# A change to a kernel

A Trainium2 kernel in raw Bass. Each change is traced through the code before it is run; then its result is given, and at the end why.

## The inputs

From the reference program:

~~~python
kernel_name = 'mk_audio_tower_d1_tok_audfeat512_r4_236433'
~~~

The reference program's inputs, by name, type and shape:

~~~text
x: float32 [16, 64, 750]
L0_tok_w1: float32 [202, 808]
L0_tok_b1: float32 [808]
L0_tok_w2: float32 [808, 128]
L0_tok_b2: float32 [128]
L0_attn_W_qkv: float32 [128, 1536]
L0_attn_W_out: float32 [512, 128]
L0_attn_b_out: float32 [128]
L0_ffn_Wr: float32 [128, 8]
L0_ffn_W1: float32 [8, 128, 512]
L0_ffn_b1: float32 [8, 512]
L0_ffn_W2: float32 [8, 512, 128]
L0_ffn_b2: float32 [8, 128]
~~~

## The kernel

This version passes the check below. Parts that the changes do not touch are left out, as marked.

~~~python
import math
from contextlib import ExitStack
import numpy as np
import concourse.bass as bass
from concourse import mybir
ds = bass.ds
class Tally:
    def __init__(self, sem):
        self.sem, self.base, self.k = sem, 0, 0
    def up(self, n=1):
        self.k += n
        return self.base + self.k
    def now(self):
        return self.base + self.k
    def enter(self, i, start, per):
        self.start, self.per, self.outer = start, per, self.base + self.k
        self.base, self.k = self.outer + (i - start) * per, 0
    def leave(self, trips):
        assert self.k == self.per, (self.k, self.per)
        self.base, self.k = self.outer + trips * self.per, 0
class Counts:
    def __init__(self, sems):
        self.t = {n: Tally(s) for n, s in sems.items()}
    def up(self, name, n=1):
        return self.t[name].up(n)
    def job(self, s):
        return s, self.t[f"slot{s}"].up()
    def enter(self, i, start, per):
        self.loop = per
        for n, k in per.items():
            self.t[n].enter(i, start, k)
    def leave(self, trips):
        for n in self.loop:
            self.t[n].leave(trips)
PLAN = [("score", 4), ("turn", 0), ("out", 1), ("turn", 1), ("relu", 2), ("score", 5), ("mix", 0),
# ... lines 36 to 41 left out
NO_JOB = ("mix", "relu", "relu next", "columns", "real imaginary", "magnitudes", "half phases",
          "every hidden")
BEFORE = ("hid", "emb", "col1", "qk", "v", "next", "relu next")
AFTER = (("out", 1), ("col2", 0), ("logit", 0))
FIRST = [("first", 0), ("first", 3), ("first", 2), ("first", 1), ("magnitudes", 2), ("emb", 0)]
START = [("columns", 3), ("half phases", 1), ("col1", 0), ("real imaginary", 3), ("qk", 0),
# ... lines 48 to 50 left out
END = [("out", 1), ("every hidden", 0), ("col2", 0), ("logit", 0)]
STEPS = [("residual", 1), ("second norm", 0), ("largest", 2), ("thresholds", 2), ("largest", 3), ("settle", 2),
         ("thresholds", 3), ("largest", 0), ("settle", 3), ("thresholds", 0),
         ("largest", 1), ("settle", 0), ("thresholds", 1), ("residual", 0), ("settle", 1), ("first norm", 0)]
STEPS_BEFORE = tuple((s, d) for s in ("largest", "thresholds", "settle") for d in (0, 1))
STEPS_AFTER = (("residual", 1), "second norm")
def steps(skip=()):
    return [(step, n) for step, n in STEPS
            if not (skip and (AFTER[0] in skip and (step in STEPS_AFTER or (step, n) in STEPS_AFTER)
                              or "next" in skip and (step, n) in STEPS_BEFORE
                              or "emb" in skip and step == "first norm"))]
def walk(c, plan, skip=()):
    at = 0
    for kind, n in plan:
        job = None
# ... lines 66 to 75 left out
def per_round(rounds):
    n = {f"slot{s}": 0 for s in range(4)}
    at = 0
    for kind, k in PLAN:
        if kind not in NO_JOB:
            n[f"slot{at % 3}"] += rounds
            at += 1
        elif kind == "mix" and k % 4 == 0:
            n["slot3"] += rounds
    return n
def audio_tower(nc, x, tok_w1, tok_b1, tok_w2, tok_b2, w_qkv, w_out, b_out, w_r, e_w1, e_b1, e_w2, e_b2,
                cos_c, sin_c, out):
    f32, bf16, i32 = mybir.dt.float32, mybir.dt.bfloat16, mybir.dt.int32
    ALU, ACT, AX = mybir.AluOpType, mybir.ActivationFunctionType, mybir.AxisListType
    RMAX, RADD = bass.bass_isa.ReduceOp.max, bass.bass_isa.ReduceOp.add
    P = 128
    B, CH, T = x.shape
    PATCH = 200
    S = -(-T // PATCH)
    BINS = PATCH // 2 + 1
    HALF = PATCH // 2
    HID = tok_w1.shape[1]
    D = tok_w2.shape[1]
    MT = HID // P
    MR = HID - MT * P
    DH = 64
    HALVES = ((0, MR), (DH, DH + MR))
    ROWS = B * CH
    PARTS = ROWS * S // 1024
    NTOK = ROWS * S
    NT = NTOK // P
    G = NTOK // 512
    SEQ = NTOK // B
    HEADS = 8
    INNER = HEADS * DH
    E = w_r.shape[1]
    F = e_w1.shape[2]
    GE = E - 1
    CAP = min(1024, NTOK)
    CT = CAP // P
    EPS = 1e-5
    TINY = 1e-36
    SIGN, PI_BITS = -2147483648, 0x40490FDB
    LOWEST = -3.0e38
    rows2 = nc.dram_tensor("rows2", (NTOK, D), f32, kind="Internal").ap()
    plane = [nc.dram_tensor(f"plane{e}", (NTOK, D), f32, kind="Internal").ap() for e in range(GE)]
    ctx = ExitStack()
    with ctx:
        def sb(name, shape, dt=f32):
            return ctx.enter_context(nc.sbuf_tensor(name, shape, dt))
# ... lines 126 to 190 left out
        NS = 8
# ... lines 192 to 226 left out
        JB = 8
        BITS = 30
# ... lines 229 to 252 left out
        lo_hot = cut([P, NT, P], bf16)
        hi_hot = cut([P, NT, CT])
        hi_val = cut([P, NT, 5, CT], bf16)
        parts = cut([P, 5, CT])
        lo_f = cut([P, E, NT])
        lo_e = cut([P, NT])
        iota_b = cut([P, P], bf16)
        hi_f = cut([P, E, NT])
        slot_f = sb("slot_f", [P, CT])
        slot_w = cut([P, E, CT])
        slot_i = cut([P, E, CT], i32)
        NZ = 2
        z = [cut([P, NT, D]) for i in range(NZ)]
        every_y = z[1]
        every_w = cut([P, NT])
        eh = cut([P, F // P, CAP])
        vh = [hid, cut([P, F // P, 512])]
        cut = back(NTOK)
# ... lines 271 to 278 left out
        ew1 = [cut([P, F]) for i in range(2)]
        ew2 = [cut([P, F // P, D]) for i in range(2)]
        eb1 = [cut([P, F // P]) for i in range(2)]
        eb2 = [cut([P, D]) for i in range(2)]
        gather_at = [cut([P, CT], i32) for i in range(2)]
        add_at = [cut([P, CT], i32) for i in range(2)]
        xg = [cut([P, CT, D]) for i in range(2)]
        xg_t = cut([P, CAP])
        cut = back()
        y = [cut([P, CT, D]) for i in range(2)]
        ps = [ctx.enter_context(nc.psum_tensor(f"ps{i}", [P, 1024], f32)) for i in range(4)]
        names = ["slot0", "slot1", "slot2", "slot3",
                 "full0", "full1", "full2", "full3",
                 "free0", "free1", "free2", "free3",
                 "held", "pool_held",
                 "x_in", "zero_ok", "basis_in", "w1_in", "tok_w_in", "att_w_in", "const", "fold", "fold_used",
                 "re_ok", "im_ok", "sq_ok", "msq_ok",
                 "mag_ok", "ratio_ok", "atan_ok", "feat_ok", "ve_ok", "rstd_ok", "xn_ok",
                 "xn2_ok", "relu_ok", "tau_ok", "more_ok", "eights_ok", "csum_ok", "cand_ok", "thr_ok", "anymore_ok", "rows_out",
                 "mx_in", "mx_ok", "ex_in", "ex_ok", "sm_in", "sm_ok", "pr_ok", "round_ok",
                 "rest_ok", "vals_ok", "cnt_in", "rk_in", "hot_ok", "hot_quarter",
                 "slots_ok", "ew_in0", "ew_in1", "xg_in0", "xg_in1", "xg_used", "y_ok", "out_half", "y_out0", "y_out1",
                 "y_free", "ew_used", "hid_zero", "plane0_in", "planes_in", "acc", "issued",
                 "every_w_in", "b2_ok", "every_y_ok", "every_ok", "z_in0", "z_used",
                 "zq_in0", "zq_in1", "zq_in2", "zq_in3", "out_ok"]
        sems = {n: None if n.startswith("slot") and n[4:].isdigit() else ctx.enter_context(nc.semaphore(n))
                for n in names}
        block = ctx.enter_context(nc.Block())
        def layernorm(v, c, tiles, to, between):
            v.drain()
            for j in range(4):
                v.bn_stats(stats[:, j, :], tiles[:, j, :])
            v.drain()
            for j in range(4):
                v.bn_aggr(mv[:, j, :], stats[:, j, :])
            v.drain()
            v.tensor_scalar(var_eps[:, :], mv[:, :, 1], EPS, None, ALU.add).then_inc(sems["ve_ok"], 1)
            between()
            v.wait_ge(sems["rstd_ok"], c.up("rstd_ok"))
            for j in range(4):
                last = v.tensor_scalar(to[:, j, :], tiles[:, j, :], mv[:, j, 0:1], rstd[:, j:j + 1],
                                       ALU.subtract, ALU.mult)
            return last
        @block.sync
        def _(sp):
            c = Counts(sems)
            for n in ("free0", "free1", "free2", "free3", "fold_used", "rows_out"):
                sp.sem_inc(sems[n], 1)
            xr = x.rearrange("b c t -> (b c) t")
            def part_in(i):
                sp.wait_ge(sems["fold_used"], i + 1)
                sp.dma_start(x_cur[:, :, 0:T], xr[i * (2 * P):(i + 1) * (2 * P), :].rearrange("(t p) n -> p t n", p=P))\
                    .then_inc(sems["x_in"], 16)
# ... lines 332 to 357 left out
            sp.wait_ge(sems["plane0_in"], 32)
            for e in range(1, GE):
                sp.dma_start(plane[e][:, :], plane[0][:, :]).then_inc(sems["planes_in"], 16)
            def rows_out(t):
                sp.wait_ge(sems["xn2_ok"], c.up("xn2_ok"))
                sp.dma_start(rows2[ds(t * 512, 512), :].rearrange("(j p) d -> p j d", p=P),
                             xn2[:, :, :]).then_inc(sems["rows_out"], 16)
# ... lines 365 to 376 left out
            def weights_in(e):
                p = e % 2
                sp.wait_ge(sems["ew_used"], e + 1)
                sp.dma_start(ew1[p][:, :], e_w1[e, :, :]).then_inc(sems[f"ew_in{p}"], 16)
                sp.dma_start(ew2[p][:, :, :], e_w2[e, :, :].rearrange("(k f) d -> f k d", f=P))\
                    .then_inc(sems[f"ew_in{p}"], 16)
                sp.dma_start(eb1[p][:, :], e_b1[e, :].rearrange("(k f) -> f k", f=P),
                             allow_slow_non_contiguous=True).then_inc(sems[f"ew_in{p}"], 16)
                sp.dma_start(eb2[p][:, :], e_b2[e, :].partition_broadcast(P)).then_inc(sems[f"ew_in{p}"], 16)
            def scattered(e):
                sp.wait_ge(sems[f"y_out{e % 2}"], (e // 2 + 1) * (16 * CT))
            for e in range(2):
                weights_in(e)
            for e in range(2, GE):
                weights_in(e)
            for e in range(GE - 2, GE):
                scattered(e)
                if e < GE - 1:
                    sp.dma_start(z[0][:, :, :], plane[e].rearrange("(p j) d -> p j d", p=P)).then_inc(sems["z_in0"], 16)
            last = plane[GE - 1].rearrange("(p j) d -> p j d", p=P)
            for q in range(4):
                rows = slice(q * NT // 4, (q + 1) * NT // 4)
# ... lines 399 to 405 left out
        def _(g):
# ... lines 407 to 425 left out
            def power():
                g.wait_ge(sems["ve_ok"], c.up("ve_ok"))
                g.tensor_tensor(rstd[:, :], var_eps[:, :], minus_half[:, :], ALU.pow)\
                    .then_inc(sems["rstd_ok"], 1)
            def anymore(d):
                g.wait_ge(sems["more_ok"], c.up("more_ok"))
                g.sem_inc(sems["pool_held"], 1)
                g.tensor_reduce(more_all[0:1, d, :], more[:, d, :], AX.C, ALU.max)\
                    .then_inc(sems["anymore_ok"], 1)
            def attention_round(skip=()):
                for step, n in steps(skip):
                    if step in ("first norm", "second norm"):
                        power()
                    elif step == "thresholds":
                        anymore(n)
# ... lines 441 to 455 left out
            for n in range(3):
                g.tensor_copy(vb2_part[n][:, :], left[:, :])
                g.drain()
                if n < 2:
                    g.tensor_tensor(vb2_left[:, :], left[:, :], vb2_part[n][:, :], ALU.subtract)
                    left = vb2_left
                    g.drain()
            g.tensor_tensor(vb2_sum[:, :], vb2_part[0][:, :], ident[0:3, 0:1].to_broadcast([3, D]), ALU.mult)
            for n in range(1, 3):
                g.tensor_tensor(vb2_part[n][:, :], vb2_part[n][:, :], ident[0:3, n:n + 1].to_broadcast([3, D]), ALU.mult)
                g.drain()
                g.tensor_tensor(vb2_sum[:, :], vb2_sum[:, :], vb2_part[n][:, :], ALU.add)
# ... lines 468 to 472 left out
            g.wait_ge(sems["mx_in"], 1)
            g.partition_all_reduce(all_max[:, :], lg_max[:, :], P, RMAX).then_inc(sems["mx_ok"], 1)
            g.wait_ge(sems["sm_in"], 1)
            g.partition_all_reduce(all_sum[:, :], ex_sum[:, :], P, RADD).then_inc(sems["sm_ok"], 1)
            g.wait_ge(sems["ex_ok"], 1)
            g.tensor_copy(vals[:, :, :, 0], iota_r[:, 0:NT].unsqueeze(1).to_broadcast([P, E, NT]))
            g.tensor_copy(vals[:, :, :, 1], iota_p[:, :].unsqueeze(1).to_broadcast([P, E, NT]))
            g.wait_ge(sems["round_ok"], 1)
            g.tensor_tensor(rest[:, :, :], pr[:, :, :], vals[:, :, :, 2], ALU.subtract).then_inc(sems["rest_ok"], 1)
            g.wait_ge(sems["round_ok"], 2)
            g.tensor_tensor(vals[:, :, :, 4], rest[:, :, :], vals[:, :, :, 3], ALU.subtract)
            g.drain()
            g.engine_nop().then_inc(sems["vals_ok"], 1)
            g.wait_ge(sems["rows_out"], 16 * G + 1)
            def gather(e, p, half=range(CT)):
                g.wait_ge(sems["slots_ok"], e + 1)
                g.wait_ge(sems["xg_used"], e + 1)
                g.sem_inc(sems["pool_held"], 1)
                for s in half:
                    g.indirect_dma_start(xg[p][:, s, :], None, rows2[:, :],
                                         bass.IndirectOffsetOnAxis(ap=gather_at[p][:, s:s + 1], axis=0))\
                        .then_inc(sems[f"xg_in{p}"], 16)
            def scatter(e):
                p = e % 2
                g.wait_ge(sems["y_ok"], e * 2 + 1)
                g.sem_inc(sems["pool_held"], 1)
                for s in range(CT):
                    if s == CT // 2:
                        if e:
                            g.wait_ge(sems[f"y_out{1 - p}"], ((e - 1) // 2 + 1) * (16 * CT))
                            g.sem_inc(sems["y_free"], 1)
                        if 0 < e < GE - 1:
                            if e == 1:
                                g.wait_ge(sems["every_ok"], 1)
                                g.sem_inc(sems["pool_held"], 1)
                            else:
                                g.wait_ge(sems["acc"], (e - 1) * 16)
                                g.sem_inc(sems["pool_held"], 1)
                            g.dma_start(h[:, :, :].rearrange("p j d -> p (j d)"),
                                        plane[e - 1].rearrange("(p j) d -> p (j d)", p=P), accum_op=ALU.add,
                                        max_dma_last_dim=8192).then_inc(sems["acc"], 16)
                        g.wait_ge(sems["y_ok"], e * 2 + 2)
                        g.sem_inc(sems["pool_held"], 1)
                    g.indirect_dma_start(plane[e][:, :], bass.IndirectOffsetOnAxis(ap=add_at[p][:, s:s + 1], axis=0),
                                         y[p][:, s, :], None).then_inc(sems[f"y_out{p}"], 16)
            g.sem_inc(sems["y_free"], 2)
            for e in range(4):
                gather(e, e % 2)
            g.wait_ge(sems["planes_in"], 16 * (GE - 1))
            for e in range(GE - 4):
                scatter(e)
                gather(e + 4, e % 2)
            for e in range(GE - 4, GE):
                scatter(e)
            g.engine_nop().then_inc(sems["issued"], 1)
        @block.scalar
        def _(a):
            c = Counts(sems)
            a.dma_start(cosb[:, :], cos_c).then_inc(sems["basis_in"], 16)
            a.dma_start(sinb[:, :], sin_c).then_inc(sems["basis_in"], 16)
            def filled(job):
                a.wait_ge(sems[f"full{job[0]}"], job[1])
            def empty(job, dst, cols, func=ACT.Copy, **kw):
                filled(job)
                s = job[0]
                a.activation(dst, ps[s][:, 0:cols], func, **kw).then_inc(sems[f"free{s}"], 1)
            def every_gelu(i, part, job):
                filled(job)
                s = job[0]
                for q in range(2):
                    m = part * 2 + q
                    last = a.activation(vh[i % 2][:, m, :], ps[s][:, q * 512:(q + 1) * 512], ACT.Gelu,
                                        bias=vb1[:, m:m + 1])
                last.then_inc(sems[f"free{s}"], 1)
            def columns(i):
                for s, (k, dst) in enumerate(((BINS, even_t), (HALF - 1, odd_t))):
                    filled(c.job(s))
                    for t in range(2):
                        last = a.activation(
                            dst[:, t * 512:(t + 1) * 512].rearrange("k (r s) -> k s r", s=S),
                            ps[s][0:k, t * 512:(t + 1) * 512].rearrange("k (s r) -> k s r", s=S), ACT.Copy)
                    last.then_inc(sems[f"free{s}"], 1)
            def real_imaginary(i):
                if i > 1:
                    a.wait_ge(sems["ratio_ok"], i - 1)
                filled(c.job(2))
                a.activation(re[i % 2][:, :], ps[2][0:BINS, :], ACT.Copy)
                a.drain().then_inc(sems["re_ok"], 1)
                filled(c.job(3))
                a.activation(im[i % 2][:, :], ps[3][0:BINS, :], ACT.Identity, bias=zero[0:BINS, :])
                a.drain().then_inc(sems["im_ok"], 1)
                a.activation(re_sq[:, :], ps[2][0:BINS, :], ACT.Square).then_inc(sems["free2"], 1)
                a.activation(im_sq[:, :], ps[3][0:BINS, :], ACT.Square).then_inc(sems["free3"], 1)
                a.drain().then_inc(sems["sq_ok"], 1)
            def magnitudes(i):
                a.wait_ge(sems["msq_ok"], i + 1)
                a.activation(f_mag[:, i * 1024:(i + 1) * 1024], mag_sq[:, :], ACT.Sqrt).then_inc(sems["mag_ok"], 1)
            def half_phases(i):
                a.wait_ge(sems["ratio_ok"], i + 1)
                for t in (2 * i, 2 * i + 1):
                    a.activation(f_ang[:, t * 512:(t + 1) * 512], f_ang[:, t * 512:(t + 1) * 512], ACT.Arctan)\
                        .then_inc(sems["atan_ok"], 1)
# ... lines 575 to 586 left out
            def attention_round(t, p, plan=PLAN, skip=()):
                for kind, n, job in walk(c, plan, skip):
                    if kind in ("first", "hid"):
                        filled(job)
                        for m in range(2 * n, min(2 * n + 2, MT)):
                            last = a.activation(hid[:, m, :], ps[job[0]][:, m % 2 * 512:(m % 2 + 1) * 512],
                                                ACT.Gelu, bias=b1c[:, m:m + 1])
                        if 2 * n == MT:
                            for r0, r1 in HALVES:
                                last = a.activation(hid_r[r0:r1, :], ps[job[0]][r0:r1, 0:256],
                                                    ACT.Gelu, bias=b1c[r0:r1, MT:MT + 1])
                        last.then_inc(sems[f"free{job[0]}"], 1)
                    elif kind == "emb":
                        filled(job)
                        a.activation(emb[:, :].rearrange("p (b n) -> p b n", b=2),
                                     ps[job[0]][:, :].rearrange("p (b n) -> p b n", b=2)[:, :, 0:2 * D], ACT.Copy)\
                            .then_inc(sems[f"free{job[0]}"], 1)
                    elif kind == "out":
                        empty(job, att[n][:, :], 2 * D)
                    elif kind == "logit":
                        filled(job)
                        a.activation(lg[:, :, ds((t - 1) * 4, 4)].rearrange("p e j -> p j e"),
                                     ps[job[0]][:, 0:4 * E].rearrange("p (j e) -> p j e", e=E), ACT.Copy)\
                            .then_inc(sems[f"free{job[0]}"], 1)
                    elif kind == "columns":
# ... lines 612 to 614 left out
                    elif kind == "magnitudes":
                        magnitudes(n)
                    elif kind == "half phases":
                        half_phases(n)
                    elif kind == "every hidden":
# ... lines 620 to 632 left out
                    elif kind in ("relu", "relu next"):
                        a.wait_ge(sems["tau_ok"], (t + 1 if kind == "relu next" else t) * 4 + (n // 2 + 1))
                        for r in range(4):
                            a.activation(prob[n % 2][:, r, :], sc[n][:, r, :], ACT.Relu,
# ... lines 637 to 656 left out
            def halved(n, part, ok):
                a.wait_ge(sems[ok], 1)
                a.activation(half16[:, :, :], part[:, :, :], ACT.Copy)
                a.drain()
                a.activation(vals[:, :, :, 2 + n], half16[:, :, :], ACT.Copy)
                a.drain().then_inc(sems["round_ok"], 1)
            def every_out(i):
                empty(c.job(2), every_y[:, i * 4:(i + 1) * 4, :].rearrange("p j d -> p (j d)"), 512)
# ... lines 665 to 689 left out
            def expert_columns():
                empty(c.job(2), xg_t[:, :], 1024)
            def expert_gelus(n, p):
                a.wait_ge(sems[f"ew_in{p}"], (n + 1) * 64)
                for m in range(F // P):
                    empty(c.job(m % 2), eh[:, m, :], 1024, ACT.Gelu, bias=eb1[p][:, m:m + 1])
# ... lines 696 to 709 left out
        def _(t_):
            c = Counts(sems)
            mm = nc.tensor.matmul
            def slot(job):
                c.hidden.pop(job[0], None)
                t_.wait_ge(sems[f"free{job[0]}"], job[1])
                return ps[job[0]]
            def emptied(job):
                t_.wait_ge(sems[f"free{job[0]}"], job[1] + 1)
            def done(job, ins):
                ins.then_inc(sems[f"full{job[0]}"], 1)
# ... lines 721 to 740 left out
            def every_hidden(i, part, job=None):
                job = job or c.job((2 if i == 1 else 3) if part == 0 else (1 if i else 3))
                c.every[i, part] = job
                o = slot(job)
                for q in range(2):
                    m = part * 2 + q
                    last = mm(o[:, q * 512:(q + 1) * 512], vw1[:, m * P:(m + 1) * P],
                              x2_all[:, i * 512:(i + 1) * 512], start=True, stop=True)
                done(job, last)
            def every_out(i, half):
                if half == 0:
                    if i == 0:
# ... lines 753 to 905 left out
            def total(n, masks):
                job = c.job(0)
                o = slot(job)
                for k, mask in enumerate(masks):
                    t_.wait_ge(sems["cnt_in"], n + (k + 1))
                    rows = o[:, k * E * JB:(k + 1) * E * JB].rearrange("p (r j) -> p r j", j=JB)
                    for j in range(0, NT, JB):
                        last = mm(rows, ones[:, :], mask[:, :, j:j + JB], start=(j == 0), stop=(j + JB == NT))
                done(job, last)
            every_hidden(0, 1)
# ... lines 916 to 945 left out
            def ranks(n, m):
                t_.wait_ge(sems["rk_in"], n + 1)
                job = c.job(0)
                o = slot(job)
                if m is eq:
                    rows = o[:, E * NT:E * (NT + JB)].rearrange("p (r j) -> p r j", j=JB)
                    for j in range(0, NT, JB):
                        mm(rows, ones[:, :], gt[:, :, j:j + JB], start=(j == 0), stop=(j + JB == NT))
                mm(o[:, 0:E * NT], not_before[:, :], m[:, :, :].rearrange("p e j -> p (e j)"), start=True, stop=True)
                done(job, mm(o[:, 512:512 + E * NT], ones[:, :], m[:, :, :].rearrange("p e j -> p (e j)"),
                             start=True, stop=True))
            ranks(0, eq)
# ... lines 958 to 962 left out
            def expert_slots(e, quarters=None):
                if quarters is None:
                    t_.wait_ge(sems["hot_ok"], e + 1)
                job = c.job(3)
                o = slot(job)
                for j in range(NT):
                    if quarters is not None and j % (NT // 4) == 0:
                        t_.wait_ge(sems["hot_quarter"], quarters + j // (NT // 4) + 1)
                    last = mm(o[:, 0:5 * CT], lo_hot[:, j, :], hi_val[:, j, :, :].rearrange("p v s -> p (v s)"),
                              start=(j == 0), stop=(j == NT - 1))
                done(job, last)
            def expert_columns(n, p):
                t_.wait_ge(sems[f"xg_in{p}"], (n + 1) * (16 * CT))
                job = c.job(2)
                o = slot(job)
                for s in range(CT):
                    last = nc.tensor.transpose(o[:, s * P:(s + 1) * P], xg[p][:, s, :], ident[:, :])
                done(job, last)
                return job
            def columns_used(job):
                emptied(job)
                t_.sem_inc(sems["xg_used"], 1)
            def expert_hidden(n, p, ahead=None, behind=1):
                t_.wait_ge(sems[f"ew_in{p}"], (n + 1) * 64)
                jobs = []
                for m in range(F // P):
                    jobs.append(c.job(m % 2))
                    o = slot(jobs[-1])
                    for q in range(CAP // 512):
                        last = mm(o[:, q * 512:(q + 1) * 512], ew1[p][:, m * P:(m + 1) * P],
                                  xg_t[:, q * 512:(q + 1) * 512], start=True, stop=True)
                    done(jobs[-1], last)
                    if m == behind and ahead is not None:
                        expert_slots(ahead)
                return jobs
            def expert_out(p, hidden):
                for job in hidden:
                    emptied(job)
                job = c.job(3)
                o = slot(job)
                for s in range(CT):
                    for k in range(F // P):
                        last = mm(o[:, s * D:(s + 1) * D], eh[:, k, s * P:(s + 1) * P], ew2[p][:, k, :],
                                  start=(k == 0), stop=(k == F // P - 1))
                    if s + 1 == CT // 2:
                        last.then_inc(sems["out_half"], 1)
                done(job, last)
            expert_slots(0, quarters=0)
            every_out(4, 1)
            every_hidden(6, 0)
            expert_slots(1, quarters=4)
            every_hidden(6, 1)
            every_out(5, 0)
            every_out(5, 1)
            columns_used(expert_columns(0, 0))
            hidden = expert_hidden(0, 0, 2, behind=0)
            columns = expert_columns(0, 1)
            every_hidden(7, 0)
            every_hidden(7, 1)
            every_out(6, 0)
            expert_slots(3)
            every_out(6, 1)
            columns_used(columns)
            expert_out(0, hidden)
            every_out(7, 0)
            every_out(7, 1)
            for e in range(1, GE):
                hidden = expert_hidden(e // 2, e % 2, e + 3 if e + 3 < GE else None)
                if e + 1 < GE:
                    columns_used(expert_columns((e + 1) // 2, (e + 1) % 2))
                expert_out(e % 2, hidden)
        @block.vector
        def _(v):
            c = Counts(sems)
            def filled(job):
                v.wait_ge(sems[f"full{job[0]}"], job[1])
                return ps[job[0]]
            def emptied(job):
                v.wait_ge(sems[f"free{job[0]}"], job[1] + 1)
            def free(job, ins):
                ins.then_inc(sems[f"free{job[0]}"], 1)
            v.sem_inc(sems["ew_used"], 2)
            v.wait_ge(sems["const"], 1)
            v.memset(x_cur[:, :, T:S * PATCH], 0.0)
            v.memset(go_w[:, :], 0.0)
            v.memset(zero[:, :], 0.0)
            v.memset(hid_r[:, :], 1.0)
            v.drain().then_inc(sems["zero_ok"], 1)
            def fold(i):
                xv = x_cur[:, :, :].rearrange("p t (s n) -> p (t s) n", n=PATCH)
                if i:
                    for s in range(2):
                        v.wait_ge(sems[f"full{s}"], i)
                v.wait_ge(sems["x_in"], (i + 1) * 16)
                v.tensor_copy(even[:, :, 0:BINS:HALF], xv[:, :, 0:BINS:HALF])
                v.tensor_tensor(even[:, :, 1:HALF], xv[:, :, 1:HALF], xv[:, :, PATCH - 1:HALF:-1], ALU.add)\
                    .then_inc(sems["fold"], 1)
                v.tensor_tensor(odd[:, :, :], xv[:, :, 1:HALF], xv[:, :, PATCH - 1:HALF:-1], ALU.subtract)\
                    .then_inc(sems["fold"], 1)
                v.drain().then_inc(sems["fold_used"], 1)
            def features(groups):
                for t in groups:
                    v.wait_ge(sems["atan_ok"], t + 1)
                    fa = f_ang[:, t * 512:(t + 1) * 512]
                    v.scalar_tensor_tensor(fa, fa, 2.0, f_cor[t // 2][:, t % 2 * 512:(t % 2 + 1) * 512],
                                           ALU.mult, ALU.add).then_inc(sems["feat_ok"], 1)
            def squares(i):
                r, m = re[i % 2], im[i % 2]
# ... lines 1071 to 1074 left out
                v.wait_ge(sems["re_ok"], i + 1)
                v.scalar_tensor_tensor(f_cor[i], r[:, :], 0.0, pi_im[:, :], ALU.is_lt, ALU.mult)
                v.wait_ge(sems["sq_ok"], i + 1)
                if i:
# ... lines 1079 to 1081 left out
            def ratios(i):
                part = slice(i * 1024, (i + 1) * 1024)
                r, m = re[i % 2], im[i % 2]
                v.wait_ge(sems["mag_ok"], i + 1)
                v.scalar_tensor_tensor(den[:, :].bitcast(i32), r[:, :].bitcast(i32), SIGN,
                                       f_mag[:, part].bitcast(i32), ALU.bitwise_and, ALU.bitwise_or)
                v.drain()
                v.tensor_tensor(den[:, :], den[:, :], r[:, :], ALU.add)
                v.drain()
                v.reciprocal(den[:, :], den[:, :])
                v.drain()
                v.tensor_tensor(f_ang[:, part], m[:, :], den[:, :], ALU.mult).then_inc(sems["ratio_ok"], 1)
            def largest(d, jobs, heads=(0, 1)):
                for u in heads:
                    emptied(jobs[u])
                v.sem_inc(sems["held"], 1)
                if 0 in heads:
                    v.drain()
                for r in range(4 * heads[0], 4 * heads[-1] + 4):
                    v.max(top[d % 2][:, r, 0:8], sc[2 * d + r // 4][:, r % 4, :])
            ahead = []
            def thresholds(d):
# ... lines 1104 to 1110 left out
                v.tensor_tensor_scan(csum[:, :, :].rearrange("p r n -> p (r n)"),
                                     seg16[:, :, :].rearrange("p r n -> p (r n)"),
                                     top[d % 2][:, :, :].rearrange("p r n -> p (r n)"), 0.0, ALU.mult, ALU.add)
                v.drain()
                v.scalar_tensor_tensor(cand[:, :, :], csum[:, :, :], -1.0, inv16[:, :, :], ALU.add, ALU.mult)
                v.drain()
                v.tensor_reduce(tau[:, d, :], cand[:, :, :], AX.X, ALU.max)
                v.drain()
                v.scalar_tensor_tensor(above[:, :], top[d % 2][:, :, 15], 1.0, tau[:, d, :], ALU.mult, ALU.is_gt,
                                       accum_out=more[:, d, :])
                v.drain().then_inc(sems["more_ok"], 1)
            def laced_thresholds(d, after, job):
# ... lines 1123 to 1133 left out
                v.tensor_tensor_scan(csum[:, :, :].rearrange("p r n -> p (r n)"),
                                     seg16[:, :, :].rearrange("p r n -> p (r n)"),
                                     top[d % 2][:, :, :].rearrange("p r n -> p (r n)"), 0.0, ALU.mult, ALU.add)\
                    .then_inc(sems["csum_ok"], 1)
                v.max(top[after % 2][:, 1, 0:8], sc[2 * after][:, 1, :])
# ... lines 1139 to 1183 left out
            def go_on():
                return v.value_load(go[0:1, 0:1], min_val=0, max_val=1) > 0
            def rest_of_refinement(d):
                newton(d)
                with v.If(go_on()):
                    newton(d)
                    with v.If(go_on()):
                        with v.Fori(0, 24):
                            with v.If(go_on()):
                                newton(d)
                            v.drain()
                        v.drain()
                v.drain()
            settled = Tally(None)
            def settle(d, more_follow):
# ... lines 1199 to 1212 left out
                nc.switch_bb(f"settled{n}")
                v.tensor_scalar(minus_tau[:, d, :], tau[:, d, :], -1.0, None, ALU.mult).then_inc(sems["tau_ok"], 1)
            def attention_round(t, skip=(), last=False):
                jobs = {(k, n): job for k, n, job in walk(c, PLAN, skip)}
# ... lines 1217 to 1220 left out
                def pair(n):
                    kind, u = ("next", 2 * n) if n < 2 else ("score", 2 * n)
                    return [jobs[kind, u], jobs[kind, u + 1]]
# ... lines 1224 to 1241 left out
            def residual(job, t, b):
                emptied(job)
                tiles = h[:, ds(t * 4 + 2 * b, 2), :]
                v.tensor_tensor(tiles, tiles, att[b][:, :].rearrange("p (j d) -> p j d", d=D), ALU.add)
            def first_norm(job, t):
                tiles = emb[:, :].rearrange("p (j d) -> p j d", d=D)
                emptied(job)
                v.sem_inc(sems["held"], 1)
                def kept():
                    v.tensor_tensor(h[:, ds(t * 4, 4), :], tiles, bob[:, :].unsqueeze(1).to_broadcast([P, 4, D]), ALU.add)
                layernorm(v, c, tiles, xn, kept).then_inc(sems["xn_ok"], 1)
            def second_norm(t, between):
                v.wait_ge(sems["rows_out"], t * 16 + 1)
                v.sem_inc(sems["held"], 1)
                layernorm(v, c, h[:, ds(t * 4, 4), :], xn2, between).then_inc(sems["xn2_ok"], 1)
# ... lines 1257 to 1330 left out
            def over_tokens(m):
                return m[:, :].unsqueeze(2).to_broadcast([P, E, NT])
            def flat(m):
                return m[:, :, :].rearrange("p e j -> p (e j)")
# ... lines 1335 to 1342 left out
            v.drain()
            v.tensor_tensor(pr[:, :, :], pr[:, :, :], over_tokens(all_sum), ALU.mult).then_inc(sems["pr_ok"], 1)
            def add_up(counts, rows):
                v.tensor_reduce(counts, ps[0][:, 0:rows * JB].rearrange("p (r j) -> p r j", j=JB), AX.X, ALU.add)\
                    .then_inc(sems["free0"], 1)
            def two_bits():
                v.drain()
                for k in range(3):
                    v.tensor_tensor(met[k][:, :, :], pr[:, :, :],
                                    nexts[:, k + 1, :].bitcast(f32).unsqueeze(2).to_broadcast([P, E, NT]), ALU.is_ge)\
                        .then_inc(sems["cnt_in"], 1)
                v.tensor_tensor(outcome[:, :, :, :], nexts[:, :, :].unsqueeze(1).to_broadcast([P, 4, 4, E]),
                                steps4[:, :, :].unsqueeze(2).to_broadcast([P, 4, 4, E]), ALU.bitwise_or)
                v.drain()
                v.tensor_copy(chosen[:, :, 0, :], outcome[:, :, 0, :])
# ... lines 1358 to 1361 left out
                v.scalar_tensor_tensor(chosen[:, :, 1:4, :].bitcast(f32).rearrange("p m n e -> p m (n e)"),
                                       c24[:, :, :].rearrange("p n e -> p (n e)").unsqueeze(1).to_broadcast([P, 4, 3 * E]),
                                       float(CAP), outcome[:, :, 1:4, :].bitcast(f32).rearrange("p m n e -> p m (n e)"),
                                       ALU.is_ge, ALU.mult)
                v.drain()
                v.tensor_reduce(nexts[:, :, :].bitcast(f32), chosen[:, :, :, :].bitcast(f32)
# ... lines 1368 to 1373 left out
            v.drain()
            thr_b = nexts[:, 0, :].bitcast(f32).unsqueeze(2).to_broadcast([P, E, NT])
            v.tensor_tensor(gt[:, :, :], pr[:, :, :], thr_b, ALU.is_gt)
            v.tensor_tensor(eq[:, :, :], pr[:, :, :], thr_b, ALU.is_equal)
            def ranks(mask):
                v.drain().then_inc(sems["rk_in"], 1)
                filled(c.job(0))
                if mask is eq:
                    v.tensor_reduce(above_thr[:, :], ps[0][:, E * NT:E * (NT + JB)].rearrange("p (r j) -> p r j", j=JB),
                                    AX.X, ALU.add)
                v.tensor_tensor_scan(flat(rank), flat(seg32), ps[0][:, 512:512 + E * NT], 0.0, ALU.mult, ALU.add)
                v.drain()
                if mask is eq:
                    v.tensor_scalar(wanted[:, :], above_thr[:, :], -1.0, float(CAP), ALU.mult, ALU.add)
                v.tensor_tensor(flat(rank), flat(rank), ps[0][:, 0:E * NT], ALU.add).then_inc(sems["free0"], 1)
                v.drain()
            ranks(eq)
            v.tensor_tensor(first[:, :, :], rank[:, :, :], over_tokens(wanted), ALU.is_lt)
            v.drain()
            v.tensor_tensor(eq[:, :, :], eq[:, :, :], first[:, :, :], ALU.mult)
            v.drain()
            v.tensor_tensor(sel[:, :, :], eq[:, :, :], gt[:, :, :], ALU.add)
# ... lines 1396 to 1401 left out
            v.tensor_copy(lo_f[:, :, :], lo_i[:, :, :])
            v.scalar_tensor_tensor(hi_f[:, :, :], hi_i[:, :, :], 1.0, sel[:, :, :], ALU.add, ALU.mult)
            v.drain()
            v.wait_ge(sems["vals_ok"], 1)
            v.sem_inc(sems["held"], 1)
            def compared(j0, j1):
                for j in range(j0, j1):
                    v.tensor_scalar(lo_hot[:, j, :], iota_b[:, :], lo_e[:, j:j + 1], None, ALU.is_equal)
            def one_hots(e, first=False, quarters=False):
# ... lines 1411 to 1413 left out
                va = vals[:, ds(e, 1), :, :].rearrange("p e j n -> p (e j) n")
                if not first and not quarters:
                    compared(0, NT)
                v.tensor_tensor(hi_hot[:, :, :], iota_r[:, 1:CT + 1].unsqueeze(1).to_broadcast([P, NT, CT]),
                                hi.unsqueeze(2).to_broadcast([P, NT, CT]), ALU.is_equal)
                v.drain()
                v.tensor_tensor(hi_val[:, :, :, :], hi_hot[:, :, :].unsqueeze(2).to_broadcast([P, NT, 5, CT]),
                                va.unsqueeze(3).to_broadcast([P, NT, 5, CT]), ALU.mult)
                for q in range(4 if quarters else 0):
                    compared(q * NT // 4, (q + 1) * NT // 4)
                    v.drain().then_inc(sems["hot_quarter"], 1)
                for q in range(4 if first else 0):
                    rows = slice(q * NT // 4, (q + 1) * NT // 4)
                    v.tensor_tensor(lo_hot[:, rows, :], iota_b[:, :].unsqueeze(1).to_broadcast([P, NT // 4, P]),
                                    lo_e[:, rows].unsqueeze(2).to_broadcast([P, NT // 4, P]), ALU.is_equal)
                    v.drain().then_inc(sems["hot_quarter"], 1)
                v.drain().then_inc(sems["hot_ok"], 1)
            def slots(n, p, first=False):
                e = n * 2 + p
                job = c.job(3)
                free(job, v.tensor_copy(parts[:, :, :].rearrange("p v s -> p (v s)"), filled(job)[:, 0:5 * CT]))
                v.drain()
                if not first:
                    v.wait_ge(sems[f"xg_in{p}"], n * (16 * CT))
                v.scalar_tensor_tensor(gather_at[p][:, :], parts[:, 0, :], float(P), parts[:, 1, :], ALU.mult, ALU.add)
                v.drain().then_inc(sems["slots_ok"], 1)
                v.tensor_tensor(parts[:, 2, :], parts[:, 2, :], parts[:, 3, :], ALU.add)
                v.scalar_tensor_tensor(slot_i[:, ds(e, 1), :].rearrange("p e s -> p (e s)"), parts[:, 1, :], float(NT),
                                       parts[:, 0, :], ALU.mult, ALU.add)
                v.drain()
                v.tensor_tensor(slot_w[:, ds(e, 1), :].rearrange("p e s -> p (e s)"), parts[:, 2, :], parts[:, 4, :],
                                ALU.add)
                v.drain()
            def weighted(n, p):
                e = n * 2 + p
                v.wait_ge(sems[f"ew_in{p}"], (n + 1) * 64)
                v.wait_ge(sems["y_free"], e + 1)
                job = c.job(3)
                v.tensor_copy(add_at[p][:, :], slot_i[:, ds(e, 1), :].rearrange("p e s -> p (e s)"))
                w = slot_w[:, ds(e, 1), :].rearrange("p e s -> p (e s)")
                v.wait_ge(sems[f"ew_in{p}"], (n + 1) * 64)
                for half in range(2):
                    if half == 0:
                        v.wait_ge(sems["out_half"], e + 1)
                        v.sem_inc(sems["held"], 1)
                    else:
                        filled(job)
                        v.sem_inc(sems["held"], 1)
                    s0, s1 = half * CT // 2, (half + 1) * CT // 2
                    o3 = ps[3][:, s0 * D:s1 * D].rearrange("p (s d) -> p s d", d=D)
                    v.tensor_tensor(o3, o3, eb2[p][:, :].unsqueeze(1).to_broadcast([P, CT // 2, D]), ALU.add)
                    v.drain()
                    weigh = v.tensor_tensor(y[p][:, s0:s1, :], o3,
                                            w[:, s0:s1].unsqueeze(2).to_broadcast([P, CT // 2, D]), ALU.mult)
                    if half == 1:
                        free(job, weigh)
                        v.sem_inc(sems["ew_used"], 1)
                    v.drain().then_inc(sems["y_ok"], 1)
            def every_added(groups):
                for j in range(groups.start * 4, groups.stop * 4):
                    v.scalar_tensor_tensor(h[:, j, :], every_y[:, j, :], every_w[:, j:j + 1], h[:, j, :],
                                           ALU.mult, ALU.add)
            c.up("slot3", 5)
            one_hots(0, first=True)
            slots(0, 0, first=True)
            c.up("slot3", 1)
            one_hots(1, quarters=True)
            slots(0, 1, first=True)
            v.tensor_tensor(every_w[:, :], pr[:, E - 1, :], sel[:, E - 1, :], ALU.mult)
            one_hots(2)
            v.wait_ge(sems["every_y_ok"], 1)
            v.sem_inc(sems["held"], 1)
            every_added(range(0, 4))
            slots(1, 0)
            c.up("slot3", 1)
            one_hots(3)
            v.wait_ge(sems["every_y_ok"], 2)
            v.sem_inc(sems["held"], 1)
            every_added(range(4, 6))
            slots(1, 1)
            for e in range(4, GE):
                one_hots(e)
                weighted((e - 4) // 2, (e - 4) % 2)
                slots(e // 2, e % 2)
                if e == 4:
                    v.wait_ge(sems["every_y_ok"], 3)
                    v.sem_inc(sems["held"], 1)
                    every_added(range(6, 8))
                    v.drain().then_inc(sems["every_ok"], 1)
            for e in range(GE - 4, GE):
                weighted(e // 2, e % 2)
            v.wait_ge(sems["issued"], 1)
            v.sem_inc(sems["held"], 1)
            v.wait_ge(sems["acc"], 16 * (GE - 2))
            v.sem_inc(sems["held"], 1)
            v.wait_ge(sems["z_in0"], 16)
            v.sem_inc(sems["held"], 1)
            v.tensor_tensor(h[:, :, :], h[:, :, :], z[0][:, :, :], ALU.add).then_inc(sems["z_used"], 1)
            v.drain()
            for q in range(4):
                rows = slice(q * NT // 4, (q + 1) * NT // 4)
                v.wait_ge(sems[f"zq_in{q}"], 16)
                v.sem_inc(sems["held"], 1)
                v.tensor_tensor(h[:, rows, :], h[:, rows, :], z[1][:, rows, :], ALU.add)\
                    .then_inc(sems["z_used"], 1)
_INS = ['x', 'L0_tok_w1', 'L0_tok_b1', 'L0_tok_w2', 'L0_tok_b2', 'L0_attn_W_qkv', 'L0_attn_W_out', 'L0_attn_b_out',
        'L0_ffn_Wr', 'L0_ffn_W1', 'L0_ffn_b1', 'L0_ffn_W2', 'L0_ffn_b2']
_OUT = ((16, 256, 128), 'float32')
def spectrum_bases(patch=200):
    k, n = np.arange(patch // 2 + 1), np.arange(patch // 2 + 1)
    angle = 2.0 * np.pi * ((n[:, None] * k[None, :]) % patch) / patch
    cosines, sines = np.cos(angle), -np.sin(angle)
    sines[:, 0] = 0.0
    sines[:, -1] = 0.0
    return cosines.astype(np.float32), sines[1:-1].astype(np.float32)
def build(nc, shapes):
    args = [nc.dram_tensor(f"in_{n}_dram", shape, dt, kind="ExternalInput").ap() for n, shape, dt in shapes]
    cosines, sines = spectrum_bases()
    cos_c = nc.dram_tensor("cosines", cosines.shape, mybir.dt.float32, kind="ExternalInput").ap()
    sin_c = nc.dram_tensor("sines", sines.shape, mybir.dt.float32, kind="ExternalInput").ap()
    out = nc.dram_tensor("out_0_dram", _OUT[0], mybir.dt.float32, kind="ExternalOutput").ap()
    audio_tower(nc, *args, cos_c, sin_c, out)
def kernel(**inputs):
# ... lines 1537 to 1548 left out
    r = _run(nc, [arrays], core_ids=[0])
    return r.results[0]["out_0_dram"]
~~~

## The check

Each version is built for the chip and then run in the instruction-level simulator with its race detector on. The run must end, and the outputs must be finite and agree with the reference within bounds. A version can fail by a data race, a semaphore race, a deadlock, NaN or inf, wrong values, a read of memory that it has not written, or a refusal by the build. The simulator fills memory that was never written with NaN and refuses most reads of bytes that still belong to an earlier tile. The race detector takes semaphore waits and drains, with what follows from them, as order. Queue order serves between TensorE's matmuls and transposes, except in the row-tile case below; on another engine it does not order a compute instruction's write after an earlier compute instruction's read, whatever the distance. It also counts as data races, when nothing orders them, two engines on one PSUM bank and 32-partition quadrant, reads included; two matmuls from different row tiles of one tiling mode into one bank and quadrant; and two Pool instructions in which different Q7 cores both read or both write the same 16 partitions, the cores being counted from each operand's start partition. A wait on an engine's compute instruction covers its earlier compute instructions. Most reads of SBUF or PSUM bytes last written under another tensor's name are refused, padding included.

## Change 1, to the kernel above

~~~diff
--- before.py
+++ after.py
@@ -494,6 +494,7 @@
                         .then_inc(sems[f"xg_in{p}"], 16)
             def scatter(e):
                 p = e % 2
+                pieces = 2 if e + 1 < GE else 4
                 g.wait_ge(sems["y_ok"], e * 2 + 1)
                 g.sem_inc(sems["pool_held"], 1)
                 for s in range(CT):
@@ -511,7 +512,8 @@
                             g.dma_start(h[:, :, :].rearrange("p j d -> p (j d)"),
                                         plane[e - 1].rearrange("(p j) d -> p (j d)", p=P), accum_op=ALU.add,
                                         max_dma_last_dim=8192).then_inc(sems["acc"], 16)
-                        g.wait_ge(sems["y_ok"], e * 2 + 2)
+                    if s and s % (CT // pieces) == 0:
+                        g.wait_ge(sems["y_ok"], e * 2 + (1 + s * pieces // CT))
                         g.sem_inc(sems["pool_held"], 1)
                     g.indirect_dma_start(plane[e][:, :], bass.IndirectOffsetOnAxis(ap=add_at[p][:, s:s + 1], axis=0),
                                          y[p][:, s, :], None).then_inc(sems[f"y_out{p}"], 16)
@@ -995,7 +997,7 @@
                     if m == behind and ahead is not None:
                         expert_slots(ahead)
                 return jobs
-            def expert_out(p, hidden):
+            def expert_out(p, hidden, pieces=2):
                 for job in hidden:
                     emptied(job)
                 job = c.job(3)
@@ -1004,7 +1006,7 @@
                     for k in range(F // P):
                         last = mm(o[:, s * D:(s + 1) * D], eh[:, k, s * P:(s + 1) * P], ew2[p][:, k, :],
                                   start=(k == 0), stop=(k == F // P - 1))
-                    if s + 1 == CT // 2:
+                    if s + 1 < CT and (s + 1) % (CT // pieces) == 0:
                         last.then_inc(sems["out_half"], 1)
                 done(job, last)
             expert_slots(0, quarters=0)
@@ -1030,7 +1032,7 @@
                 hidden = expert_hidden(e // 2, e % 2, e + 3 if e + 3 < GE else None)
                 if e + 1 < GE:
                     columns_used(expert_columns((e + 1) // 2, (e + 1) % 2))
-                expert_out(e % 2, hidden)
+                expert_out(e % 2, hidden, 2 if e + 1 < GE else 4)
         @block.vector
         def _(v):
             c = Counts(sems)
@@ -1444,7 +1446,7 @@
                 v.tensor_tensor(slot_w[:, ds(e, 1), :].rearrange("p e s -> p (e s)"), parts[:, 2, :], parts[:, 4, :],
                                 ALU.add)
                 v.drain()
-            def weighted(n, p):
+            def weighted(n, p, pieces=2):
                 e = n * 2 + p
                 v.wait_ge(sems[f"ew_in{p}"], (n + 1) * 64)
                 v.wait_ge(sems["y_free"], e + 1)
@@ -1452,20 +1454,21 @@
                 v.tensor_copy(add_at[p][:, :], slot_i[:, ds(e, 1), :].rearrange("p e s -> p (e s)"))
                 w = slot_w[:, ds(e, 1), :].rearrange("p e s -> p (e s)")
                 v.wait_ge(sems[f"ew_in{p}"], (n + 1) * 64)
-                for half in range(2):
-                    if half == 0:
-                        v.wait_ge(sems["out_half"], e + 1)
+                for piece in range(pieces):
+                    if piece + 1 < pieces:
+                        v.wait_ge(sems["out_half"], e + (piece + 1))
                         v.sem_inc(sems["held"], 1)
                     else:
                         filled(job)
                         v.sem_inc(sems["held"], 1)
-                    s0, s1 = half * CT // 2, (half + 1) * CT // 2
+                    n_s = CT // pieces
+                    s0, s1 = piece * n_s, (piece + 1) * n_s
                     o3 = ps[3][:, s0 * D:s1 * D].rearrange("p (s d) -> p s d", d=D)
-                    v.tensor_tensor(o3, o3, eb2[p][:, :].unsqueeze(1).to_broadcast([P, CT // 2, D]), ALU.add)
+                    v.tensor_tensor(o3, o3, eb2[p][:, :].unsqueeze(1).to_broadcast([P, n_s, D]), ALU.add)
                     v.drain()
                     weigh = v.tensor_tensor(y[p][:, s0:s1, :], o3,
-                                            w[:, s0:s1].unsqueeze(2).to_broadcast([P, CT // 2, D]), ALU.mult)
-                    if half == 1:
+                                            w[:, s0:s1].unsqueeze(2).to_broadcast([P, n_s, D]), ALU.mult)
+                    if piece + 1 == pieces:
                         free(job, weigh)
                         v.sem_inc(sems["ew_used"], 1)
                     v.drain().then_inc(sems["y_ok"], 1)
@@ -1501,7 +1504,7 @@
                     every_added(range(6, 8))
                     v.drain().then_inc(sems["every_ok"], 1)
             for e in range(GE - 4, GE):
-                weighted(e // 2, e % 2)
+                weighted(e // 2, e % 2, 2 if e + 1 < GE else 4)
             v.wait_ge(sems["issued"], 1)
             v.sem_inc(sems["held"], 1)
             v.wait_ge(sems["acc"], 16 * (GE - 2))
~~~

### Trace

1. Hunks in the diff's order.
- `scatter`: adds `pieces`, which is 4 for e = GE-1 and otherwise 2.
- `scatter`, second hunk: the second `y_ok` wait leaves the `s == CT // 2` block and becomes a wait at each piece boundary. It touches `y_ok`, `pool_held` and `y[p]`.
- `expert_out`: gains `pieces`; `out_half` is raised after each piece but the last. It touches `ps[3]`.
- The TensorE loop passes 4 for the last expert.
- `weighted`: gains `pieces`; its loop takes `n_s = CT // pieces` slots at a time from `ps[3]` into `y[p]`.
- The last VectorE loop passes 4 for e = GE-1.

2. Sizes. `every_out` on the scalar side copies 512 columns into `every_y[:, i * 4:(i + 1) * 4, :]`, so 4·D = 512 and D = 128. The output shape also ends in 128. With `CAP = min(1024, NTOK)`, the columns handled are `CAP // 512` groups, and `expert_columns` empties 1024 columns into `xg_t`, so CAP = 1024 and CT = 8. `ps{i}` is `[P, 1024]` f32, 4 KiB per partition, which is two banks of 512 fp32: columns 0:512 and 512:1024. For pieces = 2, a piece is 4 slots, 512 columns, exactly one bank. For pieces = 4, a piece is 2 slots, 256 columns, half a bank.

3. Do the `out_half` counts agree? For e < GE-1 the condition `(s + 1) % 4 == 0` with `s + 1 < 8` fires once, at s = 3, as before. After experts 0 to GE-2 the value is GE-1. The last expert fires at s = 1, 3, 5 and brings it to GE, GE+1, GE+2. `weighted` waits `e + (piece + 1)`, which with e = GE-1 is GE, GE+1, GE+2, and then `filled(job)` for piece 3. For e = 0 with pieces 2 the wait is 1, as before. TensorE alone raises this semaphore, and its matmuls complete in order. The counts meet.

4. Do the `y_ok` counts agree? Each earlier expert raises it twice, so it stands at 2(GE-1) before the last. In `scatter`, the last expert waits 2e+1 at the top, then at s = 2, 4, 6 it waits `e * 2 + (1 + s * 4 // 8)`: 2e+2, 2e+3, 2e+4. VectorE raises it four times, after drains. For e = 1, a middle trip, s = 4 gives 2 + (1 + 8 // 8) = 4, equal to the old `e * 2 + 2`. At s = 2, the last scatter reads `y[p][:, 2, :]`, which belongs to piece 1 and is covered by 2e+2. No deadlock here.

5. Does moving the second wait alter the neighbouring Pool order? At s = 4 the block with `y_out`, `y_free` and the `acc` DMA still precedes it, as before. For the last expert `0 < e < GE - 1` is false, so there is no `acc` DMA. `y_free` is raised at s = 4 after the waits for pieces 1 and 2. VectorE has already passed its `y_free` wait of e+1 = GE: the initial 2 plus one for each e from 1 to GE-2 makes GE. No cycle results.

6. Do the shapes hold? `o3` is `[P, 2, 128]`, `eb2` is broadcast to `[P, n_s, D]`, and `w[:, s0:s1]` has two columns. The adds have one PSUM tensor input and one SBUF tensor input, in fp32, which is legal for VectorE. `free(job, weigh)` and `ew_used` still fire once, at the last piece.

7. Who else is in the bank while VectorE works on a piece? Take the last expert. TensorE runs
`last = mm(o[:, s * D:(s + 1) * D], eh[:, k, s * P:(s + 1) * P], ew2[p][:, k, :], ...)`.
After s = 1 it raises `out_half` to GE. It goes on directly to s = 2 and s = 3, writing columns 256:384 and 384:512, with no wait between. VectorE, released by `v.wait_ge(sems["out_half"], e + (piece + 1))` at GE, runs `v.tensor_tensor(o3, o3, ...)` on columns 0:256 for reading and writing. Columns 0:256 and 256:512 both lie in bank 0 of `ps[3]`, and both engines span all 128 partitions, so all four quadrants are shared.

8. Does anything close it? The only waits inside `expert_out` are `emptied(job)` for the hidden jobs and `slot(job)`, all before the s loop. Nothing from VectorE is awaited by s = 2 or 3. On VectorE, no wait before piece 0's arithmetic covers those matmuls: `y_free`, `ew_in` and `out_half` at GE are all satisfied without them. The pair is unordered. The Trainium skill's PSUM page says that two engines on one bank and quadrant collide even at disjoint columns, with an error and lost data.

9. The same holds in bank 1: piece 2 is released at GE+2, after s = 5, covering columns 512:768, while TensorE writes s = 6 and 7 at 768:1024. Pieces 1 and 3 come after their banks are complete. With pieces = 2, s = 0..3 filled bank 0 wholly before the release and TensorE then moved to bank 1, so the earlier experts stay clean.

10. Weighing. The counts, shapes and scatter order close. The fault left is the bank conflict on `ps[3]` in the last expert, between matmuls s = 2, 3 and VectorE's first add, which the detector counts as a data race. No semaphore fault or hang precedes it in the printed lines. The forecast is a data race.

Verdict before the run: it fails with a data race (chance of passing: 3 in 100).

### Result

The version failed with a data race.

~~~text
PsumBankConflict: PSUM bank conflict (core 0): DVE READ(ps3) and the earlier PE WRITE(ps3) both use PSUM bank 6, partitions 0-31, and nothing orders them: the earlier instruction is PE instruction #2676 and engine DVE is only synchronized with PE instructions through #2668.
Prior Instruction I-5340 :  PE Matmult out=[dt.float32@ps3_set+384:[[1024, 128], [1, 128]]] in=[dt.float32@back_set+7108:[[12288, 128], [1, 128]], dt.float32@front_set+19816:[[23552, 128], [1, 128]]] start_tensor_calc=False stop_tensor_calc=True tile_size=(128, 128) tile_position=(0, 0)  update:S[out_half]++1
Current Instruction I-12696 : DVE TensorTensor out=[dt.float32@ps3_set:[[1024, 128], [1, 256]]] in=[dt.float32@ps3_set:[[1024, 128], [1, 256]], dt.float32@back_set+7756:[[12288, 128], [0, 2], [1, 128]]] op=AluOpType.add 
~~~

## Trying a fix

Step 7 found this fault: I-5340, PE #2676, writes `ps3` columns 384:512 at s = 3, while I-12696 reads 0:256 in bank 6, covered only through #2668, the s = 1 release. Step 9 names the twin. A repair must make VectorE await each whole bank, yet keep four `y_ok` pieces.

~~~diff
--- before.py
+++ after.py
@@ -1456,6 +1456,6 @@
                 v.wait_ge(sems[f"ew_in{p}"], (n + 1) * 64)
                 for piece in range(pieces):
-                    if piece + 1 < pieces:
-                        v.wait_ge(sems["out_half"], e + (piece + 1))
+                    if piece < pieces // 2:
+                        v.wait_ge(sems["out_half"], e + pieces // 2)
                         v.sem_inc(sems["held"], 1)
                     else:
~~~

With four pieces, pieces 0 and 1 wait for GE+1, raised by the last matmul of s = 3, and pieces 2 and 3 wait for the full job. VectorE then enters a bank only after its final write. With two pieces the wait stays e+1. The third `out_half` increment follows the counted ones on TensorE, so it should be safe. `y_ok` still rises four times. A left-out line counting `held` is the small remaining risk. Chance of passing: 93 in 100.

The patched version passed the check.

The pass confirms that the `ps[3]` conflict is gone and that the counts still meet; the patched version was not run on a chip. It cures the fault and keeps the four `y_ok` steps. It gives up the overlap of VectorE's pieces 0 and 2 with matmuls in their own bank: the first and third `out_half` increments release nothing alone. "A repair must make VectorE await each whole bank" is too strict: TensorE could instead wait for VectorE to finish a piece before it writes more of that bank, and pieces placed in separate banks would also do.

## Why change 1 failed

The deciding rule is in the stated check and the Trainium skill's page "PSUM — Partial Sum Buffer": two engines must not touch one bank and quadrant unordered, even at disjoint columns. Before the change, each `out_half` increment or full job released one half of the output, which is exactly one bank. By that page a chip raises `PSUM_COLLISION` when such accesses coincide, with wrong reads or dropped writes; that harm was not run here.

The trace in hindsight. The forecast was right. Steps 7 and 8 decided it and hold. Step 5 is false in one place: "`y_free` is raised at s = 4 after the waits for pieces 1 and 2". At s = 4 the increment precedes the piece 2 wait, so only the waits for pieces 0 and 1 stand before it; its no-cycle finding still holds. Step 9's second conflict, in the other bank of `ps[3]`, is not in the printed message; the patched version removes it by making piece 2 wait for the full job. No deciding step rested on left-out lines.

To carry over. When a handoff of PSUM results from TensorE to VectorE is cut into finer pieces, check that every later matmul into the bank and quadrants of a released piece is ordered after VectorE's accesses to that piece; disjoint columns are not enough.
